# Ordering of the mid-block rescale in the three-sweep Sturm recurrence on VectorE

A Trainium2 kernel in raw Bass, reviewed for correctness before it was run.

## The reference

~~~python
import numpy as np
import jax
import jax.numpy as jnp
def _softmax(x, axis=-1):
    return jax.nn.softmax(x, axis=axis)
def _gelu(x):
    return jax.nn.gelu(x, approximate=True)
def _silu(x):
    return jax.nn.silu(x)
def _sigmoid(x):
    return jax.nn.sigmoid(x)
def _layernorm(x, axis=-1, eps=1e-05):
    m = jnp.mean(x, axis=axis, keepdims=True)
    v = jnp.var(x, axis=axis, keepdims=True)
    return (x - m) / jnp.sqrt(v + eps)
def _scatter_add(tgt, idx, src, axis=0):
    return tgt.at[idx].add(src)
def _segment_sum(src, seg, n):
    return jax.ops.segment_sum(src, seg, n)
kernel_name = 'mk_adj_preln_d2_adj_r2_e2e5a5'
def setup_inputs(seed: int=0):
    np.random.seed(seed)
    _w = jnp.asarray
    def _rec_inputs():
        import jax
        import jax.numpy as jnp
        _gk = jax.random.key(seed)
        x = -0.0003929 + 0.9999 * jax.random.normal(jax.random.fold_in(_gk, 1), (32, 256, 128), jnp.float32)
        _a = jax.random.bernoulli(jax.random.fold_in(_gk, 2), 0.015625, (256, 256))
        _a = jnp.logical_or(_a, jnp.swapaxes(_a, -1, -2))
        _a = jnp.logical_or(_a, jnp.eye(256, dtype=bool))
        _af = _a.astype(jnp.float32)
        _d = jnp.maximum(_af.sum(-1), 1.0) ** (-0.5)
        _af = _af * _d[..., :, None] * _d[..., None, :]
        adj = _af
        return (x, adj)
    x, adj = _rec_inputs()
    def _L0_gnn_setup():
        import jax, jax.numpy as jnp
        import numpy as np
        B, N, D_IN, HID, D_OUT = (64, 512, 128, 128, 128)
        key = jax.random.key(seed)
        kf, ka, kw1, kw2 = jax.random.split(key, 4)
        features = jax.random.normal(kf, (B, N, D_IN), dtype=jnp.float32)
        A = jax.random.uniform(ka, (N, N), dtype=jnp.float32)
        A = 0.5 * (A + A.T)
        lim1 = float(np.sqrt(6.0 / (D_IN + HID)))
        lim2 = float(np.sqrt(6.0 / (HID + D_OUT)))
        W1 = jax.random.uniform(kw1, (D_IN, HID), minval=-lim1, maxval=lim1, dtype=jnp.float32)
        b1 = jnp.zeros((HID,), jnp.float32)
        W2 = jax.random.uniform(kw2, (HID, D_OUT), minval=-lim2, maxval=lim2, dtype=jnp.float32)
        b2 = jnp.zeros((D_OUT,), jnp.float32)
        return {'features': features, 'A': A, 'W1': W1, 'b1': b1, 'W2': W2, 'b2': b2}
    _L0_gnn_all = _L0_gnn_setup()
    _L0_gnn_in = {k: v for k, v in _L0_gnn_all.items() if k in ('W1', 'b1', 'W2', 'b2')}
    del _L0_gnn_all
    def _L1_gnn_setup():
        import jax, jax.numpy as jnp
        import numpy as np
        B, T, D, H = (64, 1024, 128, 128)
        MAX_SKIP = 4
        def _lstm_last(Wih, Whh, bih, bhh, xs):
            N, _, Hd = xs.shape
            bias = bih + bhh
            def step(carry, x_t):
                h, c = carry
                g = x_t @ Wih.T + h @ Whh.T + bias
                i, f, gg, o = jnp.split(g, 4, axis=-1)
                c = jax.nn.sigmoid(f) * c + jax.nn.sigmoid(i) * jnp.tanh(gg)
                h = jax.nn.sigmoid(o) * jnp.tanh(c)
                return ((h, c), None)
            init = (jnp.zeros((N, Hd), xs.dtype), jnp.zeros((N, Hd), xs.dtype))
            (h_last, _), _ = jax.lax.scan(step, init, jnp.swapaxes(xs, 0, 1))
            return h_last
        key = jax.random.key(seed)
        ks = jax.random.split(key, 8)
        s = 0.05
        x = jax.random.normal(ks[0], (B, T, D), jnp.float32)
        adj = jax.random.uniform(ks[1], (T, T), jnp.float32) / T
        Wg0 = jax.random.normal(ks[2], (D, H), jnp.float32) * s
        bg0 = jnp.zeros((H,), jnp.float32)
        Wg1 = jax.random.normal(ks[3], (H, H), jnp.float32) * s
        bg1 = jnp.zeros((H,), jnp.float32)
        Wih = jax.random.normal(ks[4], (MAX_SKIP, 4 * H, H), jnp.float32) * s
        Whh = jax.random.normal(ks[5], (MAX_SKIP, 4 * H, H), jnp.float32) * s
        bih = jax.random.normal(ks[6], (MAX_SKIP, 4 * H), jnp.float32) * s
        bhh = jax.random.normal(ks[7], (MAX_SKIP, 4 * H), jnp.float32) * s
        return dict(x=x, adj=adj, Wg0=Wg0, bg0=bg0, Wg1=Wg1, bg1=bg1, Wih=Wih, Whh=Whh, bih=bih, bhh=bhh)
    _L1_gnn_all = _L1_gnn_setup()
    _L1_gnn_in = {k: v for k, v in _L1_gnn_all.items() if k in ('Wg0', 'bg0', 'Wg1', 'bg1', 'Wih', 'Whh', 'bih', 'bhh')}
    del _L1_gnn_all
    return {'x': x, 'adj': adj, 'L0_gnn_W1': _L0_gnn_in['W1'], 'L0_gnn_b1': _L0_gnn_in['b1'], 'L0_gnn_W2': _L0_gnn_in['W2'], 'L0_gnn_b2': _L0_gnn_in['b2'], 'L1_gnn_Wg0': _L1_gnn_in['Wg0'], 'L1_gnn_bg0': _L1_gnn_in['bg0'], 'L1_gnn_Wg1': _L1_gnn_in['Wg1'], 'L1_gnn_bg1': _L1_gnn_in['bg1'], 'L1_gnn_Wih': _L1_gnn_in['Wih'], 'L1_gnn_Whh': _L1_gnn_in['Whh'], 'L1_gnn_bih': _L1_gnn_in['bih'], 'L1_gnn_bhh': _L1_gnn_in['bhh']}
def reference(x, adj, L0_gnn_W1, L0_gnn_b1, L0_gnn_W2, L0_gnn_b2, L1_gnn_Wg0, L1_gnn_bg0, L1_gnn_Wg1, L1_gnn_bg1, L1_gnn_Wih, L1_gnn_Whh, L1_gnn_bih, L1_gnn_bhh):
    import jax
    import jax.numpy as jnp
    def _L0_gnn_ref(features, A, W1, b1, W2, b2):
        import jax, jax.numpy as jnp
        import numpy as np
        B, N, D_IN, HID, D_OUT = (64, 512, 128, 128, 128)
        deg = jnp.sum(A, axis=0) + jnp.sum(A, axis=1) - jnp.diagonal(A)
        d_inv_sqrt = jnp.where(deg > 0, jax.lax.rsqrt(deg), 0.0)
        L = jnp.diag(deg) - A
        L_norm = d_inv_sqrt[:, None] * L * d_inv_sqrt[None, :]
        _, U = jnp.linalg.eigh(L_norm)
        agg = jnp.einsum('mn,bnd->bmd', U.T, features)
        h = jax.nn.relu(agg @ W1 + b1)
        out = h @ W2 + b2
        return jnp.einsum('nm,bmd->bnd', U, out)
    def _L1_gnn_ref(x, adj, Wg0, bg0, Wg1, bg1, Wih, Whh, bih, bhh):
        import jax, jax.numpy as jnp
        import numpy as np
        B, T, D, H = (64, 1024, 128, 128)
        MAX_SKIP = 4
        def _lstm_last(Wih, Whh, bih, bhh, xs):
            N, _, Hd = xs.shape
            bias = bih + bhh
            def step(carry, x_t):
                h, c = carry
                g = x_t @ Wih.T + h @ Whh.T + bias
                i, f, gg, o = jnp.split(g, 4, axis=-1)
                c = jax.nn.sigmoid(f) * c + jax.nn.sigmoid(i) * jnp.tanh(gg)
                h = jax.nn.sigmoid(o) * jnp.tanh(c)
                return ((h, c), None)
            init = (jnp.zeros((N, Hd), xs.dtype), jnp.zeros((N, Hd), xs.dtype))
            (h_last, _), _ = jax.lax.scan(step, init, jnp.swapaxes(xs, 0, 1))
            return h_last
        h = jax.nn.relu(jnp.einsum('ts,bsh->bth', adj, x @ Wg0 + bg0))
        h = jax.nn.relu(jnp.einsum('ts,bsh->bth', adj, h @ Wg1 + bg1))
        Bv, Tv, Hd = h.shape
        for p in range(1, MAX_SKIP + 1):
            nw = Tv // p
            wins = h[:, :nw * p, :].reshape(Bv * nw, p, Hd)
            last = _lstm_last(Wih[p - 1], Whh[p - 1], bih[p - 1], bhh[p - 1], wins)
            idx = jnp.arange(nw) * p + (p - 1)
            h = h.at[:, idx, :].set(last.reshape(Bv, nw, Hd))
        return h
    h = jnp.maximum(_layernorm(x, axis=-1), 0.0)
    x = x + _L0_gnn_ref(h, adj, L0_gnn_W1, L0_gnn_b1, L0_gnn_W2, L0_gnn_b2)
    h = jnp.maximum(_layernorm(x, axis=-1), 0.0)
    x = x + _L1_gnn_ref(h, adj, L1_gnn_Wg0, L1_gnn_bg0, L1_gnn_Wg1, L1_gnn_bg1, L1_gnn_Wih, L1_gnn_Whh, L1_gnn_bih, L1_gnn_bhh)
    return x
_drawn_inputs = setup_inputs
def setup_inputs(seed=0):
    import zlib
    import numpy as np
    out = dict(_drawn_inputs(seed))
    spreads = {'L0_gnn_b1': (0.0, 0.1),
     'L0_gnn_b2': (0.0, 0.1),
     'L1_gnn_bg0': (0.0, 0.8),
     'L1_gnn_bg1': (0.0, 0.8)}
    factors = {'L1_gnn_Wg0': 8.0,
     'L1_gnn_Wg1': 8.0,
     'L1_gnn_Wih': 7.944,
     'L1_gnn_Whh': 8.0,
     'L1_gnn_bih': 3.172,
     'L1_gnn_bhh': 3.219}
    for name, (base, spread) in spreads.items():
        noise = np.random.default_rng([zlib.crc32(name.encode()), seed]).standard_normal(out[name].shape)
        drawn = base * np.exp(spread * noise) if base else spread * noise
        out[name] = jnp.asarray(drawn.astype(out[name].dtype))
    for name, factor in factors.items():
        out[name] = (out[name] * factor).astype(out[name].dtype)
    return out
~~~

## The kernel before

This version failed with a data race:

~~~text
RaceCondition: Single-core race (core 0)
READ(O) without proper synchronization with prior op WRITE(O) which is DVE instruction #4402, but this READ is only synchronized with DVE instructions through #4401.
Prior Instruction I-22575 : DVE TensorScalarPtr wait:S[dve_link]>=177 out=[dt.float32@O_set+384:[[8192, 128], [1, 64]]] in=[dt.float32@O_set+128:[[8192, 128], [1, 64]], dt.float32@neh_set+35:[[128, 128], [1, 1]], dt.float32@pa_set:[[128, 128], [1, 64]]] op0=AluOpType.mult reverse0=False op1=AluOpType.add reverse1=False apply_transpose=False is_tensor_scalar_addr=False is_scalar_tensor_tensor=True is_tensor_tensor_scan=False negate_second_output=False  update:S[dve_link]++1
Current Instruction I-22582 : DVE TensorTensor wait:S[dve_link]>=172 out=[dt.float32@O_set+256:[[8192, 128], [128, 2], [1, 64]]] in=[dt.float32@O_set+256:[[8192, 128], [128, 2], [1, 64]], dt.float32@adj_sb_set+256:[[512, 128], [0, 2], [1, 64]]] op=AluOpType.mult  update:S[dve_link]++1
~~~

Parts that the change does not touch are left out, as marked.

~~~python
from contextlib import ExitStack
import concourse.bass as bass
from concourse import mybir
F32 = mybir.dt.float32
BF16 = mybir.dt.bfloat16
ALU = mybir.AluOpType
ACT = mybir.ActivationFunctionType
AX = mybir.AxisListType
P = 128
TINY = 1e-30
E2_MIN = 1e-20
SEED = 1e-15
BIG = 1e15
MINOR_MIN = 1e-25
EPS = 1e-5
N_SKIP = 4
GATE = {"i": 0, "f": 1, "g": 2, "o": 3}
def gnn_kernel(nc, x, adj, W1, b1, W2, b2, Wg0, bg0, Wg1, bg1, Wih, Whh, bih, bhh, out):
    BATCH, N, D = x.shape
    NB = N // P
    K = N - 1
    WIDE_STEPS = P - 1
    CH = 16
    STEPS = N // 2
    ROWS = P // 2
    LANES = N // ROWS
    BLK = STEPS // 2
    NCH = BLK // CH
    WIDTH = (64, 128, 64)
    PTS = max(WIDTH)
    FINE = PTS // LANES
    SPAN = 4.0
    SWEEPS = len(WIDTH)
    CUTS = N // 16 - 1
    PAIRS = BATCH // 2
    GROUPS = BATCH // 4
    SLOTS = 4
    PHASE = {p: [(p, t, None) for t in range(p)] for p in range(2, N_SKIP + 1)}
    PHASE[1] = [(1, 0, 0), (1, 0, 1)]
    SETS = PAIRS // SLOTS
    UNITS = []
# ... lines 42 to 46 left out
    NU = len(UNITS)
    SUM_AT = (4, 70, 72, 138, 142)
    W3 = N // 3
    SIX = ((W3 + 1) // 2, W3 // 2)
    assert D == P and NB == 2
    with ExitStack() as ctx:
        def sb(name, shape, dt=F32):
            return ctx.enter_context(nc.sbuf_tensor(name, shape, dt))
        def sem(name):
            return ctx.enter_context(nc.semaphore(name))
        bank = [ctx.enter_context(nc.psum_tensor(f"bank{i}", [P, 512], F32)) for i in range(8)]
# ... lines 58 to 63 left out
        X = sb("X", [P, NB, BATCH, D])
        H = sb("H", [P, NB, BATCH, D])
        O = sb("O", [P, NB, BATCH, D])
# ... lines 67 to 77 left out
        A = sb("A", [P, NB, N]); V = sb("V", [P, NB, N]); tmp = sb("tmp", [P, NB, N])
# ... lines 79 to 81 left out
        NG = sb("NG", [P, N, 2]); RC = sb("RC", [P, N, 2]); sh = sb("sh", [P, N])
# ... lines 83 to 88 left out
        RT = sb("RT", [P, NB, N]); MT = sb("MT", [P, NB, N]); Rm = sb("Rm", [P, NB, N])
# ... lines 90 to 100 left out
        R = o_rows[:, 18:22].rearrange("p r n -> p (r n)").rearrange("p (b k j) -> p b k j", b=NB, j=2)
# ... lines 102 to 113 left out
        SEGS = 4 * (N // CH)
# ... lines 115 to 133 left out
        HT = O[:].rearrange("p b a d -> p (b a d)").rearrange("p (a n) -> p a n", n=N)
# ... lines 135 to 137 left out
        S = {n: sem(n) for n in """x_in adj_in w_in b_in lw_in consts dve_link colsum deg_rdy root0 diag_rdy drow_rdy lap_rdy
# ... lines 139 to 299 left out
        def _(act):
# ... lines 301 to 307 left out
            def norm1(k):
                for first, what in zip(SUM_AT, ("sum", "mean", "var", "root", "norm")):
# ... lines 310 to 317 left out
                    elif what == "mean":
                        act.wait_ge(S["ln_sum"], NB * BATCH)
                        a(nmean[:], tot[:], ACT.Copy, scale=-1.0 / D).then_inc(S["ln_mean"], 1)
                    elif what == "var":
                        if n == 0:
                            act.wait_ge(S["ln_mean"], 1)
                        a(xjunk[:], X[:, b, i], ACT.Square, bias=nmean[:, b, i:i + 1], accum_out=tot[:, b, i:i + 1]).then_inc(S["ln_var"], 1)
                    elif what == "root":
                        act.wait_ge(S["ln_var"], NB * BATCH)
                        a(rstd[:], tot[:], ACT.Sqrt, scale=1.0 / D, bias=eps_col[:]).then_inc(S["ln_root"], 1)
                    else:
                        if n == 0:
                            act.wait_ge(S["ln_shift"], 1)
                        a(H[:, b, i], X[:, b, i], ACT.Relu, scale=rstd[:, b, i:i + 1], bias=shift[:, b, i:i + 1]).then_inc(S["ln_norm"], 1)
            for k in range(K):
                c0 = k + 1
                bs = slice(0 if k < P - 1 else 1, 2)
                last = k + 1 == K
                act.wait_ge(S["sig_ready"], k + 1)
                a(root[:], bank[0][:, 0:1], ACT.Sqrt, scale=4.0).then_inc(S["root_ready"], 1)
                if not last:
                    act.wait_ge(S["p_ready"], k + 1)
                    act.wait_ge(S["c_ready"], k + 1)
                    a(ncp[:, bs], pc[:, bs], ACT.Identity, scale=RC[:, k, 1:2]).then_inc(S["ncp_ready"], 1)
                act.wait_ge(S["s_ready" if last else "gq_ready"], k + 1)
                a(sh[:, k:k + 1], bank[7 if k % 2 == 0 else 1][:, 0:1], ACT.Copy).then_inc(S["s_hist"], 1)
                norm1(k)
            act.wait_ge(S["c_ready"], K)
            a(sc[:], RC[:, :, 1], ACT.Sqrt, scale=-1.0).then_inc(S["wy_act"], 1)
            def evac(dst, src, scale=1.0):
                a(dst[:], halves(bank[src][:]), ACT.Copy, scale=scale).then_inc(S["wy_act"], 1)
            def wy(i):
                if 1 <= i <= 21:
# ... lines 351 to 711 left out
                    last = mm(gate_at(p, q, i), WlT[:, 0, p - 1, i, :], window(c, p, t, part), start=True, stop=(t == 0))
                    if t:
                        last = mm(gate_at(p, q, i), WlT[:, 1, p - 1, i, :], hst[:, q, 0:n], start=False, stop=True)
                last.then_inc(S["gate_ps"], 1)
                if (p, t) == (4, 1) and gr:
                    give_back(c - SLOTS, 2 * q + 1)
            for q in range(SLOTS):
                c = PAIRS - SLOTS + q
                pe.wait_ge(S["h_rdy"], NU - SLOTS + 1 + q)
                pe.wait_ge(S["out_add"], c - SLOTS + 1)
                give_back(c, 2 * q + 1)
        @block.vector
        def _(dve):
            v = nc.vector
            n_link = [0]
            def link(ins):
                n_link[0] += 1
                ins.then_inc(S["dve_link"], 1)
                dve.wait_ge(S["dve_link"], n_link[0])
            def mark(ins):
                n_link[0] += 1
                return ins.then_inc(S["dve_link"], 1)
            tt, ts, stt = v.tensor_tensor, v.tensor_scalar, v.scalar_tensor_tensor
            dve.wait_ge(S["adj_in"], 16)
            dve.wait_ge(S["consts"], 5)
            link(v.tensor_reduce(rs[:], adj_sb[:], AX.X, ALU.add))
            link(tt(tmp[:], adj_sb[:], ident[:], ALU.mult))
            link(v.tensor_reduce(dg[:], tmp[:], AX.X, ALU.add))
            link(tt(rs[:], rs[:], dg[:], ALU.subtract))
            dve.wait_ge(S["colsum"], 1)
            link(tt(deg[:], rs[:], bank[0][:, 0:2], ALU.add))
            link(ts(pos[:], deg[:], 0.0, None, ALU.is_gt))
            link(ts(rs[:], deg[:], 1.0, None, ALU.mult))
            ts(deg[:], deg[:], TINY, None, ALU.max).then_inc(S["deg_rdy"], 1)
            dve.wait_ge(S["root0"], 1)
            link(v.reciprocal(dinv[:], sq[:]))
            link(tt(dinv[:], dinv[:], pos[:], ALU.mult))
            for b in range(NB):
                ins = ts(tmp[:, b], ident[:, b], dinv[:, b:b + 1], None, ALU.mult)
            ins.then_inc(S["diag_rdy"], 1)
            dve.wait_ge(S["drow_rdy"], 1)
            link(v.tensor_copy(drow[:], bank[1][:, 0:N]))
            ts(tmp[:], ident[:], SEED, None, ALU.mult).then_inc(S["seed_rdy"], 1)
            for b in range(NB):
                link(stt(out=A[:, b], in0=ident[:, b], scalar=rs[:, b:b + 1], in1=adj_sb[:, b], op0=ALU.mult, op1=ALU.subtract))
                ins = stt(out=A[:, b], in0=A[:, b], scalar=dinv[:, b:b + 1], in1=drow[:], op0=ALU.mult, op1=ALU.mult)
            ins.then_inc(S["lap_rdy"], 1)
            dve.wait_ge(S["lt_rdy"], 1)
            link(tt(A[:], A[:], halves(bank[2][:]), ALU.add))
            ts(A[:], A[:], 0.5, None, ALU.mult).then_inc(S["half_upd"], 1)
            dve.wait_ge(S["half_upd"], 1)
            dve.wait_ge(S["consts"], 22)
            link(tt(R[:, :, 0, 0], A[:, :, 0], below[:, :, 0], ALU.mult))
            dve.wait_ge(S["seed_rdy"], 1)
            tt(R[:, :, 0, 0], R[:, :, 0, 0], tmp[:, :, 1], ALU.add).then_inc(S["x_ready"], 1)
            for k in range(K):
                c0 = k + 1
                b0 = 0 if k < P - 1 else 1
                bl, bs, w = range(b0, 2), slice(b0, 2), 2 - b0
                last = k + 1 == K
                xb, sb_ = bank[4 - k % 2], bank[7 if k % 2 == 0 else 1]
                x0, s_, y0_ = xb[:, c0:c0 + 1], sb_[:, 0:1], sb_[:, 1:2]
                sigma = bank[0][:, 0:1]
                pb, prn, nc_ = NG[:, k, 0:1], RC[:, k, 0:1], RC[:, k, 1:2]
                dve.wait_ge(S["xrow_ready"], k + 1)
                ts(half[:], x0, 0.0, 0.5, ALU.is_lt, ALU.subtract).then_inc(S["half_ready"], 1)
                for b in reversed(bl):
                    e = P if b == 0 else N
                    if k:
                        dve.wait_ge(S["upd1" if b else "upd0"], k)
                    v.tensor_tensor_reduce(out=junk2[:, b, c0:e], in0=A[:, b, c0:e], in1=xb[:, c0:e], scale=1.0, scalar=0.0,
                                           op0=ALU.mult, op1=ALU.add, accum_out=y[:, b:b + 1]).then_inc(S["y1_ready" if b else "y_part"], 1)
                if k == SUM_AT[3] + 1:
                    dve.wait_ge(S["ln_root"], 1)
                    v.reciprocal(rstd[:], rstd[:]).then_inc(S["ln_rstd"], 1)
                if b0 == 0:
                    dve.wait_ge(S["y_part"], k + 1)
                    dve.wait_ge(S["y01_ready"], k + 1)
                    stt(out=y[:, 0:1], in0=bank[6][:, 0:1], scalar=below[:, 0, k:k + 1], in1=y[:, 0:1], op0=ALU.mult, op1=ALU.add).then_inc(S["y0_ready"], 1)
                dve.wait_ge(S["half_ready"], k + 1)
                dve.wait_ge(S["root_ready"], k + 1)
                tt(pb, root[:], half[:], ALU.mult).then_inc(S["pb_ready"], 1)
                if not last:
                    dve.wait_ge(S["xm_ready"], k + 1)
                dve.wait_ge(S["pb_ready"], k + 1)
                stt(out=NG[:, k, 1:2], in0=pb, scalar=x0, in1=sigma, op0=ALU.mult, op1=ALU.subtract).then_inc(S["g1_ready"], 1)
                if not last:
                    if b0 == 0:
                        dve.wait_ge(S["y0_ready"], k + 1)
                    stt(out=pc[:, bs], in0=A[:, bs, c0], scalar=pb, in1=y[:, bs], op0=ALU.mult, op1=ALU.subtract, reverse1=True).then_inc(S["p_ready"], 1)
                dve.wait_ge(S["g1_ready"], k + 1)
                v.reciprocal(RC[:, k, :], NG[:, k, :]).then_inc(S["c_ready"], 1)
                if last:
                    break
                dve.wait_ge(S["c_ready"], k + 1)
                tt(cx[:, bs], xm[:, bs], nc_.to_broadcast([P, w]), ALU.mult).then_inc(S["cx_ready"], 1)
                dve.wait_ge(S["s_ready"], k + 1)
                stt(out=gqn[:], in0=prn, scalar=s_, in1=y0_, op0=ALU.mult, op1=ALU.subtract, reverse1=True).then_inc(S["gq_ready"], 1)
                dve.wait_ge(S["t_ready"], k + 1)
                dve.wait_ge(S["gq_ready"], k + 1)
                stt(out=R[:, bs, k + 1, 0], in0=cx[:, bs], scalar=gqn[:], in1=tm[:, bs], op0=ALU.mult, op1=ALU.subtract, reverse1=True).then_inc(S["x_ready"], 1)
                todo = [b for b in reversed(bl) if c0 + 1 < (P if b == 0 else N)]
                dve.wait_ge(S["kc_ready"], k + 1)
                dve.wait_ge(S["prow_ready"], k + 1)
                stt(out=wk[:], in0=bank[5][:, c0:c0 + 1], scalar=gqn[:], in1=kc[:], op0=ALU.add, op1=ALU.mult).then_inc(S["w_ready"], 1)
                for b in reversed(range(2)):
                    e = P if b == 0 else N
                    if b in todo:
                        stt(out=A[:, b, c0 + 1:e], in0=bank[5][:, c0 + 1:e], scalar=cx[:, b:b + 1], in1=A[:, b, c0 + 1:e], op0=ALU.mult, op1=ALU.add).then_inc(S["add1" if b else "add0"], 1)
                    if b == 1:
                        dve.wait_ge(S["ncp_ready"], k + 1)
                        dve.wait_ge(S["w_ready"], k + 1)
                        stt(out=zc[:, bs], in0=cx[:, bs], scalar=wk[:], in1=ncp[:, bs], op0=ALU.mult, op1=ALU.subtract, reverse1=True).then_inc(S["z_ready"], 1)
                dve.wait_ge(S["z_ready"], k + 1)
                for b in todo:
                    e = P if b == 0 else N
                    if b == 0:
                        dve.wait_ge(S["add0"], k + 1)
                    stt(out=A[:, b, c0 + 1:e], in0=xb[:, c0 + 1:e], scalar=zc[:, b:b + 1], in1=A[:, b, c0 + 1:e], op0=ALU.mult, op1=ALU.add).then_inc(S["upd1" if b else "upd0"], 1)
            dve.wait_ge(S["c_ready"], K)
            dve.wait_ge(S["s_hist"], K)
            dve.wait_ge(S["d0_ready"], 1)
            pbs, rnb2 = NG[:, :, 0], junk2[:, 0]
            v.tensor_copy(dbc[:, 0:1], bank[2][:, 0:1])
            tt(rnb2, RC[:, :, 0], RC[:, :, 0], ALU.mult)
            stt(out=ne2[:, 1:N + 1], in0=pbs, scalar=-1.0, in1=pbs, op0=ALU.mult, op1=ALU.mult)
            v.memset(ne2[:, 0:1], 0.0)
            link(stt(out=off[:], in0=pbs, scalar=-1.0, in1=pbs, op0=ALU.mult, op1=ALU.max))
            link(tt(dbc[:, 1:N], sh[:, 0:K], rnb2[:, 0:K], ALU.mult))
            link(ts(ne2[:, 1:N], ne2[:, 1:N], -E2_MIN, None, ALU.min))
            link(tt(gh[:], dbc[:], off[:], ALU.add))
            link(tt(gl[:], dbc[:], off[:], ALU.subtract))
            link(tt(gh[:, 1:N], gh[:, 1:N], off[:, 0:N - 1], ALU.add))
            link(tt(gl[:, 1:N], gl[:, 1:N], off[:, 0:N - 1], ALU.subtract))
            link(v.tensor_reduce(bnd[:, 0:1], gh[:], AX.X, ALU.max))
            link(v.tensor_reduce(bnd[:, 1:2], gl[:], AX.X, ALU.min))
            link(tt(bnd[:, 2:3], bnd[:, 0:1], bnd[:, 1:2], ALU.subtract))
            link(ts(bnd[:, 2:3], bnd[:, 2:3], 1e-6, None, ALU.max))
            link(ts(bnd[:, 2:3], bnd[:, 2:3], 1.0 / SPAN, None, ALU.mult))
            link(v.reciprocal(bnd[:, 7:8], bnd[:, 2:3]))
            link(ts(bnd[:, 3:4], bnd[:, 1:2], bnd[:, 7:8], -0.005 * SPAN, ALU.mult, ALU.add))
            link(v.memset(bnd[:, 4:5], 1.01 * SPAN / (ROWS * WIDTH[0])))
            step = bnd[:, 4:5]
            link(stt(out=bnd[:, 5:6], in0=bnd[:, 1:2], scalar=-1.0, in1=bnd[:, 0:1], op0=ALU.mult, op1=ALU.max))
            link(ts(bnd[:, 5:6], bnd[:, 5:6], bnd[:, 7:8], 8 * 2.0 ** -24, ALU.mult, ALU.mult))
            v.tensor_copy(dbh[0:ROWS], dbc[0:ROWS, 0:STEPS])
            v.tensor_copy(dbh[ROWS:P], dbc[ROWS:P, N - 1:N - 1 - STEPS:-1])
            v.tensor_copy(neh[0:ROWS], ne2[0:ROWS, 0:STEPS])
            link(v.tensor_copy(neh[ROWS:P], ne2[ROWS:P, N:N - STEPS:-1]))
            link(ts(dbh[:], dbh[:], bnd[:, 7:8], None, ALU.mult))
            link(ts(neh[:], neh[:], bnd[:, 7:8], bnd[:, 7:8], ALU.mult, ALU.mult))
            link(ts(e2mid[:], ne2[:, STEPS:STEPS + 1], bnd[:, 7:8], bnd[:, 7:8], ALU.mult, ALU.mult))
            def changes(n, w):
                dve.wait_ge(S["sgn_ready"], n + 1)
                if n % 2 == 0 and n:
                    dve.wait_ge(S["sgn_carry"], n // 2)
                if n >= 2:
                    dve.wait_ge(S["sweep_ps"], n - 1)
                o = 8 * (n % 2)
                tt(chg[:, :, o:o + 8, 0:w], sgn[:, :, o + 1:o + 9, 0:w], sgn[:, :, o:o + 8, 0:w], ALU.mult).then_inc(S["chg_ready"], 1)
            def pair(j, w):
                return poly[:, ring_u(j):ring_v(j) + 1:ring_v(j) - ring_u(j), 0:w]
            def begin(w):
                for row, rows, val in ((14, 1, 0.0), (15, 1, 1.0), (30, 1, 0.0), (31, 2, 1.0), (33, 1, 0.0)):
                    ins = v.memset(poly[:, row:row + rows, 0:w], val)
                return mark(ins)
            for s in range(SWEEPS):
                w = WIDTH[s]
                if s == 0:
                    link(ts(lam[:, 0:w], grid[:], step, bnd[:, 3:4], ALU.mult, ALU.add))
                else:
                    f = w // LANES
                    link(ts(step, step, 1.0 / f, None, ALU.mult))
                    for j in range(LANES):
                        ins = ts(lam[:, j * f:(j + 1) * f], fine[:, 0:f], step, lo[:, j:j + 1], ALU.mult, ALU.add)
                    link(ins)
                if s == 0:
                    dve.wait_ge(S["v_ready"], K)
                    dve.wait_ge(S["wy_act"], 1)
                    begin(w)
                lam2 = lam[:, 0:w].unsqueeze(1).to_broadcast([P, 2, w])
                dve.wait_ge(S["dve_link"], n_link[0])
                done_a = done_b = ("dve_link", n_link[0])
                for j in range(BLK):
                    n = 2 * s * NCH + j // 8
                    if n >= 2 and j % 8 == 0:
                        dve.wait_ge(S["sgn_ready"], n - 1)
                    if j % 8 == 4 and j > 8:
                        changes(n - 1, w)
                    if j == 36:
                        dve.wait_ge(S["dve_link"], scale)
                        mark(tt(poly[:, 2:4, 0:w], poly[:, 2:4, 0:w], pr[:, 0:1, 0:w].to_broadcast([P, 2, w]), ALU.mult))
                        done_a = ("dve_link", n_link[0])
                        uv_now = poly[:, 18:46].rearrange("p (e i) w -> p e i w", e=2)[:, :, 0:2, 0:w]
                        mark(tt(uv_now, uv_now, pr[:, 1:2, 0:w].unsqueeze(1).to_broadcast([P, 2, 2, w]), ALU.mult))
                        done_b = ("dve_link", n_link[0])
                    dve.wait_ge(S[done_a[0]], done_a[1])
                    mark(stt(out=pa[:, 0:w], in0=lam[:, 0:w], scalar=dbh[:, j:j + 1], in1=poly[:, ring_a(j), 0:w], op0=ALU.subtract, op1=ALU.mult))
                    prod_a = n_link[0]
                    dve.wait_ge(S[done_b[0]], done_b[1])
                    mark(stt(out=pb2[:, :, 0:w], in0=lam2, scalar=dbh[:, BLK + j:BLK + j + 1], in1=pair(j, w), op0=ALU.subtract, op1=ALU.mult))
                    prod_b = n_link[0]
                    dve.wait_ge(S["dve_link"], prod_a)
                    mark(stt(out=poly[:, ring_a(j + 1), 0:w], in0=poly[:, ring_a(j - 1), 0:w], scalar=neh[:, j:j + 1], in1=pa[:, 0:w], op0=ALU.mult, op1=ALU.add))
                    done_a = ("dve_link", n_link[0])
                    dve.wait_ge(S["dve_link"], prod_b)
                    ins = stt(out=pair(j + 1, w), in0=pair(j - 1, w), scalar=neh[:, BLK + j:BLK + j + 1], in1=pb2[:, :, 0:w], op0=ALU.mult, op1=ALU.add)
                    if j % 8 == 7:
                        ins.then_inc(S["poly_half"], 1)
                        done_b = ("poly_half", n + 1)
                    else:
                        mark(ins)
                        done_b = ("dve_link", n_link[0])
                    if j in (31, 59):
                        dve.wait_ge(S[done_b[0]], done_b[1])
                        ra = ring_a(j)
                        uv_now = poly[:, 30:34] if j == 31 else poly[:, 26:38].rearrange("p (e i) w -> p e i w", e=2)[:, :, 0:2]
                        v.tensor_reduce(pm[:, 0, 0:w], poly[:, ra:ra + 2, 0:w].rearrange("p i w -> p w i"), AX.X, ALU.max, apply_absolute_value=True)
                        if j == 31:
                            mark(v.tensor_reduce(pm[:, 1, 0:w], uv_now[:, :, 0:w].rearrange("p i w -> p w i"), AX.X, ALU.max, apply_absolute_value=True))
                        else:
                            mark(v.tensor_reduce(pm[:, 1, 0:w], uv_now[:, :, :, 0:w].rearrange("p e i w -> p w e i"), AX.XY, ALU.max, apply_absolute_value=True))
                        scale = n_link[0]
                    elif j in (32, 60):
                        dve.wait_ge(S["dve_link"], scale)
                        mark(ts(pm[:, :, 0:w], pm[:, :, 0:w], TINY, None, ALU.max))
                        scale = n_link[0]
                    elif j in (33, 61):
                        dve.wait_ge(S["dve_link"], scale)
                        mark(v.reciprocal(pr[:, :, 0:w], pm[:, :, 0:w]))
                        scale = n_link[0]
                x_ab, x_uv = ab[:, :, 0:w], uvs[:, :, 0:w]
                dve.wait_ge(S[done_b[0]], done_b[1])
                tt(x_ab, poly[:, 14:16, 0:w], pr[:, 0:1, 0:w].to_broadcast([P, 2, w]), ALU.mult)
                link(tt(x_uv, poly[:, 30:34, 0:w], pr[:, 1:2, 0:w].to_broadcast([P, 4, w]), ALU.mult))
                tt(x_uv[:, 0:2], x_uv[:, 0:2], x_ab[:, 1:2].to_broadcast([P, 2, w]), ALU.mult)
                link(tt(x_uv[:, 2:4], x_uv[:, 2:4], x_ab[:, 0:1].to_broadcast([P, 2, w]), ALU.mult))
                tt(ends[:, :, 0:w], x_uv[:, 0:2], x_uv[:, 2:4], ALU.add).then_inc(S["ends_in"], 1)
                tt(mid[:, 0, 0:w], x_ab[:, 0], x_ab[:, 1], ALU.mult)
                link(tt(mid[:, 1, 0:w], x_ab[:, 0], poly[:, 31, 0:w], ALU.mult))
                dve.wait_ge(S["ends_in"], s + 1)
                link(tt(mid[:, 1, 0:w], mid[:, 1, 0:w], ends[:, 1, 0:w], ALU.mult))
                ts(mid[:, 0, 0:w], mid[:, 0, 0:w], 0.0, 2.0, ALU.is_gt, ALU.mult)
                link(ts(mid[:, 1, 0:w], mid[:, 1, 0:w], 0.0, 2.0, ALU.is_gt, ALU.mult))
                tt(corr[:, 0:w], mid[:, 1, 0:w], mid[:, 0, 0:w], ALU.subtract).then_inc(S["corr_ready"], 1)
                changes(2 * (s + 1) * NCH - 1, w)
                if s + 1 < SWEEPS:
                    begin(WIDTH[s + 1])
                dve.wait_ge(S["down_cp"], s + 1)
                x0, x1, y0, y1 = down[:, 0, 0:w], down[:, 1, 0:w], bank[7][:, 0:w], bank[7][:, w:2 * w]
                m0, m1, m2, m3, m4 = (mid[:, i, 0:w] for i in range(5))
                tt(m0, x0, y0, ALU.mult)
                tt(m1, x1, y1, ALU.mult)
                tt(m2, x0, y1, ALU.mult)
                link(tt(m3, x0, x1, ALU.mult))
                link(stt(out=m4, in0=m0, scalar=e2mid[:], in1=m1, op0=ALU.mult, op1=ALU.add))
                link(tt(m0, m4, m2, ALU.mult))
                link(ts(m1, m0, 0.0, 2.0, ALU.is_gt, ALU.mult))
                link(ts(m2, m3, 0.0, 2.0, ALU.is_gt, ALU.mult))
                link(tt(m3, m1, m2, ALU.subtract))
                dve.wait_ge(S["sweep_ps"], 2 * (s + 1) * NCH)
                v.tensor_reduce(shift_sum[:, 0:w], bank[0][:].rearrange("p (g i) -> p i g", i=w), AX.X, ALU.add).then_inc(S["sweep_used"], 1)
                dve.wait_ge(S["sweep_used"], s + 1)
                link(tt(shift_sum[:, 0:w], shift_sum[:, 0:w], m3, ALU.add))
                if s == 0:
                    link(v.memset(shift_sum[:, w:w + 1], 1.0))
                    tau = tau_row[:].rearrange("p q a r -> p (q a r)")
                    link(ts(ind1, tau, shift_sum[:, w - 1:w], None, ALU.is_gt))
                    link(ts(ind0, tau, shift_sum[:, 0:1], None, ALU.is_gt))
                    tt(ind0, ind0, ind1, ALU.subtract).then_inc(S["loc_in"], 1)
                    dve.wait_ge(S["loc_ps"], 1)
                    for j in range(LANES):
                        link(ts(junk3[:, j], bank[7][:, j * P:j * P + w], tau_col[:, j:j + 1], None, ALU.is_lt, ALU.add, accum_out=cnt[:, j:j + 1]))
                        link(tt(cnt[:, j:j + 1], cnt[:, j:j + 1], bank[7][:, j * P + w:j * P + w + 1], ALU.mult))
                        link(stt(out=cnt[:, j:j + 1], in0=bank[7][:, j * P + w + 1:j * P + w + 2], scalar=float(w), in1=cnt[:, j:j + 1], op0=ALU.mult, op1=ALU.add))
                else:
                    for j in range(LANES):
                        link(ts(junk3[:, j, 0:f], shift_sum[:, j * f:(j + 1) * f], tau_col[:, j:j + 1], None, ALU.is_lt, ALU.add, accum_out=cnt[:, j:j + 1]))
                link(ts(cnt[:], cnt[:], -1.0, 0.0, ALU.add, ALU.max))
                base = bnd[:, 3:4].to_broadcast([P, LANES]) if s == 0 else lo[:]
                link(stt(out=lo[:], in0=cnt[:], scalar=step, in1=base, op0=ALU.mult, op1=ALU.add))
            half_step = bnd[:, 6:7]
            link(ts(half_step, step, 0.5, None, ALU.mult))
            for o in range(2):
                rows = slice(o * ROWS, (o + 1) * ROWS)
                ins = ts(lamj[rows, :], lo[rows, o:LANES:2], bnd[rows, 6:7], bnd[rows, 2:3], ALU.add, ALU.mult)
            link(ins)
            inv = bnd[:, 7:8]
            for j in range(2):
                ts(dl4[:, j], dbc[:], lamj[:, j:j + 1], inv, ALU.subtract, ALU.mult)
                ts(dl4[:, 2 + j], dbc[:, ::-1], lamj[:, j:j + 1], inv, ALU.subtract, ALU.mult)
            link(ts(nbs[:], NG[:, :, 0], inv, -1.0, ALU.mult, ALU.mult))
            for j in range(2):
                ts(nn4[:, j], ne2[:, 0:N], inv, inv, ALU.mult, ALU.mult)
                ts(nn4[:, 2 + j], ne2[:, N:0:-1], inv, inv, ALU.mult, ALU.mult)
            dve.wait_ge(S["wy_pe"], 21)
            for e in range(2):
                v.memset(uv[:, :, e, 0], float(e))
                ins = v.memset(uv[:, :, e, 1], float(1 - e))
            link(ins)
            dseg, nseg = (m.rearrange("p q (c i) -> p (q c) i", i=CH) for m in (dl4, nn4))
            def wide(m, i):
                return m[:, :, i:i + 1].to_broadcast([P, SEGS, 2])
            tt(term1[:, 0], wide(nseg, 0), uv[:, :, :, 0], ALU.mult)
            for i in range(CH):
                mark(tt(term0, wide(dseg, i), uv[:, :, :, i + 1], ALU.mult))
                if i + 1 < CH:
                    tt(term1[:, (i + 1) % 2], wide(nseg, i + 1), uv[:, :, :, i + 1], ALU.mult)
                dve.wait_ge(S["dve_link"], n_link[0])
                link(tt(uv[:, :, :, i + 2], term0, term1[:, i % 2], ALU.add))
            for e in range(2):
                ins = stt(out=seg[:, :, e], in0=uv[:, :, e, CH:CH + 2], scalar=-1.0, in1=uv[:, :, e, CH:CH + 2], op0=ALU.mult, op1=ALU.max)
            link(ins)
            link(v.tensor_reduce(segm, seg.rearrange("p c o e -> p c (o e)"), AX.X, ALU.max))
            link(ts(segm, segm, TINY, None, ALU.max))
            link(v.reciprocal(segm, segm))
            for o in range(2):
                ins = tt(seg[:, :, o], uv[:, :, :, CH + 1 - o], segm.unsqueeze(2).to_broadcast([P, SEGS, 2]), ALU.mult)
            v.memset(lead[:, :, 0, 1], 0.0)
            link(v.memset(lead[:, :, 0, 0], 1.0))
            hop = seg.rearrange("p (q c) o e -> p q c o e", q=4)
            for c in range(N // CH - 1):
                link(tt(prod[:], hop[:, :, c], lead[:, :, c].unsqueeze(2).to_broadcast([P, 4, 2, 2]), ALU.mult))
                link(tt(lead[:, :, c + 1], prod[:, :, :, 0], prod[:, :, :, 1], ALU.add))
                if c % 4 == 3:
                    at_ = lead[:, :, c + 1]
                    link(stt(out=lmag[:], in0=at_, scalar=-1.0, in1=at_, op0=ALU.mult, op1=ALU.max))
                    link(v.tensor_reduce(lmax[:], lmag[:], AX.X, ALU.max))
                    link(ts(lmax[:], lmax[:], TINY, None, ALU.max))
                    link(v.reciprocal(lmax[:], lmax[:]))
                    link(tt(at_, at_, lmax[:].unsqueeze(2).to_broadcast([P, 4, 2]), ALU.mult))
            first = lead.rearrange("p q c e -> p (q c) e")
            for e in range(2):
                ins = tt(uv[:, :, e, 1:CH + 2], uv[:, :, e, 1:CH + 2], first[:, :, e:e + 1].to_broadcast([P, SEGS, CH + 1]), ALU.mult)
            link(ins)
            link(tt(uv[:, :, 0, 1:CH + 2], uv[:, :, 0, 1:CH + 2], uv[:, :, 1, 1:CH + 2], ALU.add))
            pp = uv[:, :, 0].rearrange("p (q c) i -> p q c i", q=4)
            dve.wait_ge(S["wy_pool"], 14)
            now = pp[:, :, :, 1:CH + 2]
            link(ts(rec, now, 0.0, MINOR_MIN, ALU.is_equal, ALU.mult))
            link(tt(now, now, rec, ALU.add))
            link(v.reciprocal(rec, now))
            q_, r_ = (m.rearrange("p q (c i) -> p q c i", i=CH) for m in (q4, r4))
            tt(q_, pp[:, :, :, 2:CH + 2], rec[:, :, :, 0:CH], ALU.mult)
            link(tt(r_, pp[:, :, :, 1:CH + 1], rec[:, :, :, 1:CH + 1], ALU.mult))
            ts(q4, q4, BIG, -BIG, ALU.min, ALU.max)
            link(ts(r4, r4, BIG, -BIG, ALU.min, ALU.max))
            qb, rb = q4[:, 2:4, ::-1], r4[:, 2:4, ::-1]
            link(tt(gam[:], q4[:, 0:2], dl4[:, 0:2], ALU.subtract))
            link(tt(gam[:], gam[:], qb, ALU.add))
            link(tt(gam[:], gam[:], gam[:], ALU.mult))
            link(v.tensor_reduce(gmin[:], gam[:], AX.X, ALU.min))
            for j in range(2):
                link(ts(delta[:, j], gam[:, j], gmin[:, j:j + 1], None, ALU.is_le))
                link(v.tensor_tensor_scan(junk2[:, j], ones[:, 0:1].to_broadcast([P, N]), delta[:, j], 0.0, ALU.mult, ALU.add))
                link(stt(out=delta[:, j], in0=junk2[:, j], scalar=1.0, in1=delta[:, j], op0=ALU.is_le, op1=ALU.mult))
            nbb = nbs[:].unsqueeze(1).to_broadcast([P, 2, N])
            tt(aa[:], r4[:, 0:2], nbb, ALU.mult)
            v.memset(bb[:, :, 0:1], 0.0)
            link(tt(bb[:, :, 1:N], rb[:, :, 1:N], nbb[:, :, 0:N - 1], ALU.mult))
            for j in range(2):
                v.tensor_tensor_scan(zr[:, j], bb[:, j], delta[:, j], 0.0, ALU.mult, ALU.add)
                link(v.tensor_tensor_scan(zl[:, j, ::-1], aa[:, j, ::-1], delta[:, j, ::-1], 0.0, ALU.mult, ALU.add))
            link(tt(z[:], zr[:], zl[:], ALU.add))
            link(tt(z[:], z[:], delta[:], ALU.subtract))
            for j in range(2):
                ins = v.tensor_tensor_reduce(out=junk2[:, j], in0=z[:, j], in1=z[:, j], scale=1.0, scalar=0.0, op0=ALU.mult, op1=ALU.add, accum_out=ssq[:, j:j + 1])
            ins.then_inc(S["z_norm"], 1)
            dve.wait_ge(S["bgm_ps"], 1)
            v.tensor_copy(b2bc[:], bank[6][:, 0:D])
            v.tensor_copy(rowsum_T[:], bank[6][0:1, N:2 * N]).then_inc(S["biases"], 1)
            dve.wait_ge(S["bgm_ps"], 2)
            v.tensor_copy(bg0m[:], bank[5][:, 0:N].rearrange("p (b d) -> p b d", b=NB))
            v.tensor_copy(bg1m[:], bank[5][:, N:2 * N]).then_inc(S["biases"], 1)
            dve.wait_ge(S["z_root"], 1)
            link(v.reciprocal(rn[:], zn[:]))
            for j in range(2):
                link(ts(z[:, j], z[:, j], rn[:, j:j + 1], None, ALU.mult))
            e_, sg_, t_, a_, b_, g_, ok_, st_, w_ = (cut[n_][:] for n_ in ("e", "sg", "t", "a", "b", "g", "ok", "st", "w"))
            at = slice(15, 255, 16)
            nbc = nbs[:, at].unsqueeze(1).to_broadcast([P, 2, CUTS])
            link(ts(e_, off[:, at].unsqueeze(1).to_broadcast([P, 2, CUTS]), inv, None, ALU.mult))
            link(ts(sg_, nbc, 0.0, 2.0, ALU.is_ge, ALU.mult))
            link(ts(sg_, sg_, -1.0, None, ALU.add))
            link(tt(t_, sg_, z[:, :, 16:256:16], ALU.mult))
# ... lines 1097 to 1214 left out
_INS = ['x', 'adj', 'L0_gnn_W1', 'L0_gnn_b1', 'L0_gnn_W2', 'L0_gnn_b2', 'L1_gnn_Wg0', 'L1_gnn_bg0', 'L1_gnn_Wg1', 'L1_gnn_bg1',
        'L1_gnn_Wih', 'L1_gnn_Whh', 'L1_gnn_bih', 'L1_gnn_bhh']
def kernel(**inputs):
# ... lines 1218 to 1222 left out
    for name in _INS:
        a = np.ascontiguousarray(inputs[name])
        arrays[f"in_{name}"] = a
        args.append(nc.dram_tensor(f"in_{name}", a.shape, mybir.dt.from_np(a.dtype), kind="ExternalInput").ap())
    args.append(nc.dram_tensor("out_0", inputs["x"].shape, F32, kind="ExternalOutput").ap())
# ... lines 1228 to 1231 left out
~~~

## The change

Each sweep advances a Sturm recurrence for 64 steps on VectorE, and partway through it divides the running polynomials by a maximum taken a few steps earlier, so that float32 stays in range. The rescale at step 36 multiplies the two newest rows of the `a` ring, and the two newest rows of the `u`/`v` pair, in place by `pr`. The change makes each of the two multiplies wait for the last writer of the rows it scales: `done_a` for the `a` rows and `done_b` for the pair. Those waits also cover the reciprocal that produced `pr`.

~~~diff
--- before.py
+++ after.py
@@ -898,12 +898,13 @@
                         dve.wait_ge(S["sgn_ready"], n - 1)
                     if j % 8 == 4 and j > 8:
                         changes(n - 1, w)
                     if j == 36:
-                        dve.wait_ge(S["dve_link"], scale)
+                        dve.wait_ge(S[done_a[0]], done_a[1])
                         mark(tt(poly[:, 2:4, 0:w], poly[:, 2:4, 0:w], pr[:, 0:1, 0:w].to_broadcast([P, 2, w]), ALU.mult))
                         done_a = ("dve_link", n_link[0])
                         uv_now = poly[:, 18:46].rearrange("p (e i) w -> p e i w", e=2)[:, :, 0:2, 0:w]
+                        dve.wait_ge(S[done_b[0]], done_b[1])
                         mark(tt(uv_now, uv_now, pr[:, 1:2, 0:w].unsqueeze(1).to_broadcast([P, 2, 2, w]), ALU.mult))
                         done_b = ("dve_link", n_link[0])
                     dve.wait_ge(S[done_a[0]], done_a[1])
                     mark(stt(out=pa[:, 0:w], in0=lam[:, 0:w], scalar=dbh[:, j:j + 1], in1=poly[:, ring_a(j), 0:w], op0=ALU.subtract, op1=ALU.mult))
~~~

## The check

The check is the build for the chip, then a run in the instruction-level simulator with its race detector on. The run must end, and the outputs must be finite and agree with the reference within bounds. The ways it can end:

A. it passes
B. a data race: two accesses to the same memory (SBUF, PSUM or DRAM) that nothing orders, a PSUM bank conflict among them
C. a semaphore race: a wait that different increments can meet, or an increment or clear that is not ordered with a wait and can change what the wait sees
D. deadlock or hang: instructions wait on each other for ever, whether the build finds the cycle, the simulator stops, or the run times out
E. NaN or inf turns up in an output or on the way
F. wrong values: finite, but they differ from the reference by more than the check allows
G. a read of memory that was never written or still holds another tile's data, or an access out of bounds
H. the build refuses the kernel: no space, an operand or instruction that the hardware rules do not allow, or a check of the builder such as low-precision accumulation
I. the chip stops the program with an error

## The review, before the run

**The reported race.** At j=35 the DVE issues `pa`, `pb2`, the `a` update and the pair update. The message shows the `a` update waiting for `dve_link`>=177, so these four raise the semaphore to 177, 178, 179 and 180. The `a` update writes `ring_a(36)`, which is row 3 (offset 384). The old rescale waited only for `scale`=172, the reciprocal of j=33. With the engine's earlier wait for 178, that covered the stream through `pb2` and not the `a` update.

**First multiply now.** `dve.wait_ge(S[done_a[0]], done_a[1])` waits for 179. Row 2 was written at 175 and row 3 at 179, so both reads are ordered. `pr` was written at 172, so dropping the explicit `scale` wait loses nothing. The last reader of row 2 was `pa` of j=35 (177), so the in-place write is ordered too.

**Second multiply now.** `done_b` from j=35 is `("dve_link", 180)`, because 35 % 8 is 3 and the `poly_half` branch is not taken. The view `poly[:, 18:46]` split by `e=2` has a stride of 14 rows, so it touches rows 18, 19, 32 and 33. From the initial rows in `begin` and the reduce views at j=31 and j=59, `u` has 16 rows from 16 and `v` is in 32 and 33 at these steps. That gives u(35), u(36), v(35) and v(36), the right four. Row writers are at 176 and 180, and the last `pb2` reader is at 178.

**After the rescale.** `done_a` becomes 181 and `done_b` 182. `pa` of j=36 waits for 181, and `pb2` waits for 182. The `a` update reads scaled row 2 after `prod_a`. The pair update reads scaled rows 18 and 32 after `prod_b`. Both members of each recurrence are scaled by one positive factor, so signs and the linear relation survive.

**Sign readers on the other engine.** Rows 0–7 and 16–23 belong to the half j=32..39, which `poly_half` releases only at j=39. Their previous contents were half 2. At j=32 the code waits `sgn_ready` >= n-1 = 3, so that read is finished. `changes(n-1, w)` at j=36 waits for half 3, already released at j=31, so there is no cycle.

**The reduce, clamp and reciprocal chains.** The reduces at j=31 and j=59 wait for `done_b` first, and the later links wait for `scale`. The j=61 write of `pr` follows both step-36 readers, already ordered by the wait for `done_b`. After j=63 the wait on `poly_half` covers that reciprocal before `x_ab` reads it.

**Later sweeps.** Each sweep has eight halves (2·NCH=8) and n counts 0..23, so `poly_half`, `chg_ready` and `sgn_ready` keep matching. Width 128 in sweep 1 changes no row index. `begin` runs after `changes` has waited for the last half, so its memsets of rows 14, 15 and 30–33 are safe.

**Semaphores and hang.** Both new waits name counts already issued earlier on the same in-order engine, with only DVE increments visible on `dve_link`. They can neither block for ever nor be met by another increment.

**Numerics.** Values grow by roughly 4 per step: about 5e21 at step 36, then about 2e19 at step 64. The product in `mid` stays near 1e29, below the float32 limit. `TINY` guards the reciprocal.

**Least trusted place.** The definition of `poly` is hidden. The views `18:46` and `26:38` need at least 46 and 38 rows. O has 64 rows of 128, and these views already built in the version that reached the race, so a full-O view is likely. `pr` lives inside `adj_sb`, so a hidden later use of that tensor as the adjacency would give wrong values. Code after step 36 of the first sweep also has no visible clean run. The DVE part shown after the sweeps links its read-after-write pairs, including the `term0`/`term1` loop.

Chances: A 0.75, B 0.09, C 0.02, D 0.02, E 0.02, F 0.07, G 0.01, H 0.01, I 0.01.

Forecast: A

## The result

The version failed with a data race.

~~~text
RaceCondition: Single-core race (core 0)
WRITE(O) without proper synchronization with prior op READ(O) which is DVE instruction #4536, but this WRITE is only synchronized with DVE instructions through #4535.
Prior Instruction I-22847 : DVE TensorTensor wait:S[dve_link]>=298 out=[dt.bfloat16@corr_set:[[128, 128], [1, 64]]] in=[dt.float32@O_set+4736:[[8192, 128], [1, 64]], dt.float32@O_set+4608:[[8192, 128], [1, 64]]] op=AluOpType.subtract  update:S[corr_ready]++1
Current Instruction I-22857 : DVE TensorTensor wait:S[down_cp]>=1 out=[dt.float32@O_set+4608:[[8192, 128], [1, 64]]] in=[dt.float32@O_set+5248:[[8192, 128], [1, 64]], dt.float32@bank7_set:[[512, 128], [1, 64]]] op=AluOpType.mult 
~~~

## The repair

A later version passed the same check. Against the failing version:

~~~diff
--- before.py
+++ after.py
@@ -942,25 +942,25 @@
                         mark(v.reciprocal(pr[:, :, 0:w], pm[:, :, 0:w]))
                         scale = n_link[0]
                 x_ab, x_uv = ab[:, :, 0:w], uvs[:, :, 0:w]
                 dve.wait_ge(S[done_b[0]], done_b[1])
                 tt(x_ab, poly[:, 14:16, 0:w], pr[:, 0:1, 0:w].to_broadcast([P, 2, w]), ALU.mult)
                 link(tt(x_uv, poly[:, 30:34, 0:w], pr[:, 1:2, 0:w].to_broadcast([P, 4, w]), ALU.mult))
                 tt(x_uv[:, 0:2], x_uv[:, 0:2], x_ab[:, 1:2].to_broadcast([P, 2, w]), ALU.mult)
                 link(tt(x_uv[:, 2:4], x_uv[:, 2:4], x_ab[:, 0:1].to_broadcast([P, 2, w]), ALU.mult))
                 tt(ends[:, :, 0:w], x_uv[:, 0:2], x_uv[:, 2:4], ALU.add).then_inc(S["ends_in"], 1)
-                tt(mid[:, 0, 0:w], x_ab[:, 0], x_ab[:, 1], ALU.mult)
-                link(tt(mid[:, 1, 0:w], x_ab[:, 0], poly[:, 31, 0:w], ALU.mult))
+                tt(pb2[:, 0, 0:w], x_ab[:, 0], x_ab[:, 1], ALU.mult)
+                link(tt(pb2[:, 1, 0:w], x_ab[:, 0], poly[:, 31, 0:w], ALU.mult))
                 dve.wait_ge(S["ends_in"], s + 1)
-                link(tt(mid[:, 1, 0:w], mid[:, 1, 0:w], ends[:, 1, 0:w], ALU.mult))
-                ts(mid[:, 0, 0:w], mid[:, 0, 0:w], 0.0, 2.0, ALU.is_gt, ALU.mult)
-                link(ts(mid[:, 1, 0:w], mid[:, 1, 0:w], 0.0, 2.0, ALU.is_gt, ALU.mult))
-                tt(corr[:, 0:w], mid[:, 1, 0:w], mid[:, 0, 0:w], ALU.subtract).then_inc(S["corr_ready"], 1)
+                link(tt(pb2[:, 1, 0:w], pb2[:, 1, 0:w], ends[:, 1, 0:w], ALU.mult))
+                ts(pb2[:, 0, 0:w], pb2[:, 0, 0:w], 0.0, 2.0, ALU.is_gt, ALU.mult)
+                link(ts(pb2[:, 1, 0:w], pb2[:, 1, 0:w], 0.0, 2.0, ALU.is_gt, ALU.mult))
+                tt(corr[:, 0:w], pb2[:, 1, 0:w], pb2[:, 0, 0:w], ALU.subtract).then_inc(S["corr_ready"], 1)
                 changes(2 * (s + 1) * NCH - 1, w)
                 if s + 1 < SWEEPS:
                     begin(WIDTH[s + 1])
                 dve.wait_ge(S["down_cp"], s + 1)
                 x0, x1, y0, y1 = down[:, 0, 0:w], down[:, 1, 0:w], bank[7][:, 0:w], bank[7][:, w:2 * w]
                 m0, m1, m2, m3, m4 = (mid[:, i, 0:w] for i in range(5))
                 tt(m0, x0, y0, ALU.mult)
                 tt(m1, x1, y1, ALU.mult)
                 tt(m2, x0, y1, ALU.mult)
~~~

## Why

**The pair.** The prior operation is the `corr` line of the sweep tail:
`tt(corr[:, 0:w], mid[:, 1, 0:w], mid[:, 0, 0:w], ALU.subtract).then_inc(S["corr_ready"], 1)`.
Its inputs at O offsets 4736 and 4608 are rows 37 and 36 of 128 elements, so `mid[:, 1]` and `mid[:, 0]`. The current operation is `tt(m0, x0, y0, ALU.mult)`, with `m0 = mid[:, 0, 0:w]` from `m0, m1, m2, m3, m4 = (mid[:, i, 0:w] for i in range(5))`. It writes offset 4608, the row that `corr` reads. This is a write after a read, on one engine. The wait `down_cp`>=1 and the width of 64 place it in the first sweep.

**The counts.** At j=35 the `a` update is DVE instruction #4402 (`dve_link` 178 to 179), and the pair update is #4403 (180).
- j=36 issues one `changes` and two rescales: #4404 to #4406, `dve_link` 182.
- j=36..63 issue 112 recurrence instructions, three more `changes` (j=44, 52, 60) and four for the second scale. That reaches #4525. Of the 112, 108 raise `dve_link`, and three of the scale instructions do, which gives 293.
- The tail up to `corr` runs #4526 to #4536, with links 294 to 298.

So #4535 is `link(ts(mid[:, 1, 0:w], ...))`, which reaches 298, and #4536 is `corr`. Both agree with the message.

**Why nothing orders them.** `corr` raises only `corr_ready`, and no DVE wait shown names that semaphore. After it, `changes(7, w)` waits for `sgn_ready`>=8 and `sweep_ps`>=6. `begin(WIDTH[1])` issues five memsets; its `mark` raises `dve_link` but waits for nothing. Then comes `down_cp`>=1. The tool finds the DVE synchronised only through #4535, so none of these waits carries the completion of `corr`. The later wait for `sweep_ps`>=8 comes after `m0`. `m1` overwrites `mid[:, 1]` under the same condition.

**The change under review.** It cured the reported race at step 36: the run passed that point and reached #4536. It does not touch the tail. The new fault stood there already, behind the earlier stop.

**The repair.** It moves the whole `corr` chain from `mid` to the two planes of `pb2`. `corr` then reads no row that `m0` or `m1` writes, so the conflict is removed, not hidden. `pb2` is free there: its last reader is the pair update of j=63, and the DVE waits for that through `done_b` before `x_ab`. Its next writer is j=0 of the next sweep, after several `link` waits that follow `corr` in order. The six changed lines form one move; only the two reads in `corr` were in conflict. The later version passed.

A smaller repair, not run, is `dve.wait_ge(S["corr_ready"], s + 1)` before the `m0` line.

**Not settled.** The hidden lines that consume `corr_ready` and raise `down_cp` and `sgn_ready` are known only through the tool's verdict.

## On a chip

Probably only the checker objects, though no run on a chip is shown. The Trainium skill's VectorE page measures stale data for a read that directly follows a write without a semaphore, and says that one intervening DVE instruction removed it; it measures no write overtaking an earlier read. The TensorE page calls the DVE strict FIFO, and by the code one `chg` multiply and five memsets stand between `corr` and `m0`, so harm is unlikely but not excluded.

## The review in hindsight

The review verified the changed lines correctly, and its counts of 179 to 182 agree with the later message. What went wrong is an omission. The run does not contradict "The DVE part shown after the sweeps links its read-after-write pairs", but that sentence looks only at read-after-write, and only after the sweeps. In the tail inside the sweep the review ordered `pr` against `x_ab` and the memsets of `begin`; `mid` appeared only under numerics.

The review did order writes after reads at step 36 and for `pr`, but did not ask the same of `mid`. The visible code showed the open pair: `m0` and `m1` are other names for `mid[:, 0]` and `mid[:, 1]`, `corr` reads both, and it ends in `corr_ready`, on which the shown DVE code never waits. Listing, for each write to `mid`, the semaphore that proves the last reader finished would have stopped at `m0`.

The review did write that "Code after step 36 of the first sweep also has no visible clean run." That was the right warning. It should have led to the same trace of the tail and a larger chance for B than 0.09.

## What to carry to other kernels

When a fix clears a race that stopped the run early, treat the code behind that point as unchecked and trace it as closely as the fix. For every compute write into a reused scratch row, name the wait or the explicit drain that proves the last reader finished, on the same engine too; the race detector demands that order. An instruction that signals another engine's semaphore instead of the engine's own link counter leaves a gap until some later wait covers it. Resolve aliases such as `m0 = mid[:, 0]` before looking for conflicts.
